# A change to a kernel

A Trainium2 kernel in raw Bass. Each change is traced through the code before it is run; then its result is given, and at the end why.

## The inputs

The reference program's inputs, by name, type and shape:

~~~text
x: float32 [4, 512, 128]
ctx_1024: float32 [4, 32, 128]
L0_xattn_Wq: float32 [128, 128]
L0_xattn_Wk: float32 [128, 128]
L0_xattn_Wv: float32 [128, 128]
L0_xattn_gru_wih: float32 [384, 128]
L0_xattn_gru_whh: float32 [384, 128]
L0_xattn_gru_bih: float32 [384]
L0_xattn_gru_bhh: float32 [384]
L0_xattn_slot_norm_w: float32 [128]
L0_xattn_input_norm_w: float32 [128]
L0_ffn_Wg: float32 [128, 8]
L0_ffn_W1: float32 [8, 128, 512]
L0_ffn_W2: float32 [8, 512, 128]
~~~

## The kernel

This version passes the check below. Parts that the changes do not touch are left out, as marked.

~~~python
import concourse.bass as bass
from concourse import mybir
from contextlib import ExitStack
def slot_attention_and_switch_ffn(
    nc: bass.Bass,
    x: bass.AP,
    ctx_in: bass.AP,
    Wq: bass.AP,
    Wk: bass.AP,
    Wv: bass.AP,
    wih: bass.AP,
    whh: bass.AP,
    bih: bass.AP,
    bhh: bass.AP,
    slot_w: bass.AP,
    input_w: bass.AP,
    Wg: bass.AP,
    W1: bass.AP,
    W2: bass.AP,
    out: bass.AP,
):
# ... lines 22 to 27 stand in the diff
    P = 128
    B, N, D = x.shape
    M = ctx_in.shape[1]
    G3 = wih.shape[0]
    E = Wg.shape[1]
    H = W1.shape[2]
    CAP = N // E
    NG = 2
    BG = B // NG
    C = N // P
    CG = BG * C
    J = H // P
    NP = E // 2
    KG = BG * M
    NH = N // 2
# ... lines 43 to 46 left out
    HALVES = ITERS * NG
    EPS_RMS = 1e-6
    EPS_ATT = 1e-6
    EPS_LN = 1e-5
# ... lines 51 to 56 stand in the diff
            return ctx.enter_context(nc.sbuf_tensor(name, shape, dt))
        def sem(name):
            return ctx.enter_context(nc.semaphore(name))
        def sems(name, n):
            return [sem(f"{name}{i}") for i in range(n)]
        x_tok = sb("x_tok", [P, B * C, D])
        xn_tok = sb("xn_tok", [P, B * C, D])
        xT = sb("xT", [P, B, N])
        h = sb("h", [P, B, N])
        h2 = sb("h2", [P, B, N])
        Wq_t = sb("Wq_t", [P, D])
        bias_rows = sb("bias_rows", [6, D])
        norm_rows = sb("norm_rows", [2, D])
        cols = sb("cols", [P, 8])
        half_b = sb("half_b", [P, 3])
        Wg_t = sb("Wg_t", [P, E])
        Wg_c = sb("Wg_c", [P, E])
        WkvT = sb("WkvT", [P, 2, D])
# ... lines 75 to 79 left out
        VW = [sb(f"VW{b}", [P, G3]) for b in range(B)]
        W1_t = sb("W1_t", [P, E, H])
        W2_t = sb("W2_t", [P, E, J, D])
        ident = sb("ident", [P, P])
        ident_r = sb("ident_r", [P, P], f32r)
        center = sb("center", [P, P])
        mean_w = sb("mean_w", [P, M])
        fold = sb("fold", [P, P])
# ... lines 88 to 94 stand in the diff
        mv = sb("mv", [P, B * C, 2])
        rstd = sb("rstd", [P, B * C])
        gelu_one = sb("gelu_one", [P, 1])
        nmr = sb("nmr", [P, B * C])
# ... lines 99 to 115 left out
        z_b = sb("z_b", [P, B, N])
        q_b = sb("q_b", [P, B, N])
        n_b = sb("n_b", [P, B, N])
        d_b = sb("d_b", [P, B, N])
        wih_t = n_b[:, 0, 0:G3].rearrange("p (a d) -> p a d", d=D)
        whh_t = n_b[:, 1, 0:G3].rearrange("p (a d) -> p a d", d=D)
        Wk_t, Wv_t = n_b[:, 2, 0:D], n_b[:, 2, D:2 * D]
        ctx_t, ctx_n, ctx_sq = (n_b[:, 3, k * D:(k + 1) * D] for k in range(3))
        v4 = q_b[:, :, 0:P]
        lg = sb("lg", [P, B * C, E])
        lmax = sb("lmax", [P, B * C])
        lex = sb("lex", [P, B * C, E])
        lsum = sb("lsum", [P, B * C])
        gate = sb("gate", [P, B * C])
        first = sb("first", [P, B * C, E])
        fmax = sb("fmax", [P, B * C])
        mask = sb("mask", [P, B * C, E], bf16)
        mpos = sb("mpos", [P, B * C, E])
        posr = sb("posr", [P, B * C])
# ... lines 135 to 158 stand in the diff
        gate_bank = [ps[:, 2 * i:2 * i + 2, :] for i in range(BG)]
        RV = [a[:, :, 0:NH] for a in gate_bank]
        HV = [a[:, :, NH:N] for a in gate_bank]
# ... lines 162 to 171 stand in the diff
        vw_bank = [bank[1], bank[6], bank[5], bank[0]]
# ... lines 173 to 185 stand in the diff
            sem(n) for n in ("xstat", "xmv", "xrstd", "xnorm", "xnT", "hinit", "xTp", "xTc"))
        cssq, crho, cnorm, wtr, wtr_c, kv_p, kv_c, m_p, m_c, vw_p, vw_c, hb_set = (
            sem(n) for n in ("cssq", "crho", "cnorm", "wtr", "wtr_c", "kv_p", "kv_c", "m_p", "m_c", "vw_p", "vw_c", "hb_set"))
        names = ["h_ready", "sq", "ms", "msT", "mse", "rho", "rhoT", "smax", "nmax", "exp", "einv",
                 "den", "denT", "denc", "deni", "rdT", "attn", "omax", "fmx", "fold",
                 "rh", "xn", "zp", "tr", "hn", "hb", "q", "tz", "zh", "n", "c"]
        S = [{k: sem(f"{k}_{'AB'[g]}") for k in names} for g in range(NG)]
        x2T, x2P, x2st, x2mv, x2rs, x2nm, x2ln, x2c, xhi, xlv = (
# ... lines 194 to 202 stand in the diff
        def halves(a):
            return a.rearrange("p (f n) -> p f n", f=2)
        @block.sync
        def _(sp):
            def load_x(b):
                sp.dma_start(x_tok[:, b * C:(b + 1) * C, :],
# ... lines 209 to 211 left out
            sp.dma_start(Wq_t[:, :], Wq).then_inc(wq_in, 16)
            sp.dma_start(whh_t[:, :, :], whh.rearrange("(a p) d -> p a d", p=P)).then_inc(whh_in, 16)
            sp.dma_start(bias_rows[0:3, :], bih.rearrange("(a d) -> a d", d=D)).then_inc(bias_in, 16)
            sp.dma_start(bias_rows[3:6, :], bhh.rearrange("(a d) -> a d", d=D)).then_inc(bias_in, 16)
            sp.dma_start(Wg_t[:, :], Wg).then_inc(wg_in, 16)
            sp.dma_start(wih_t[:, :, :], wih.rearrange("(a p) d -> p a d", p=P)).then_inc(wih_in, 16)
            load_x(2)
            load_x(3)
# ... lines 220 to 234 stand in the diff
            nc.gpsimd.memset(tri[:, :], 1.0).then_inc(pool_set, 1)
            pool.wait_ge(pool_set, 2)
            nc.gpsimd.affine_select(out=ident[:, :], in_=ident[:, :], compare_op=ALU.not_equal, fill=1.0,
                                    base=0, pattern=[[-1, P]], channel_multiplier=1).then_inc(pool_set, 1)
# ... lines 239 to 246 stand in the diff
            pool.wait_ge(dve_set, 3)
            pool.wait_ge(cssq, 1)
            nc.gpsimd.tensor_scalar(rho_c[:, :], ssq[:, :], 1.0 / D, EPS_RMS, ALU.mult, ALU.add).then_inc(crho, 1)
            pool.wait_ge(crho, 1)
            nc.gpsimd.tensor_tensor(rho_c[:, :], rho_c[:, :], mhalf[:, 0:1], ALU.pow).then_inc(crho, 1)
            def x_rstd(b):
                cs = slice(b * C, (b + 1) * C)
                pool.wait_ge(xmv, (b + 1) * C)
                nc.gpsimd.tensor_scalar(rstd[:, cs], mv[:, cs, 1], 1.0, EPS_LN, ALU.mult, ALU.add).then_inc(xrstd, 1)
                pool.wait_ge(xrstd, 2 * b + 1)
                nc.gpsimd.tensor_tensor(rstd[:, cs], rstd[:, cs], mhalf[:, 0:C], ALU.pow).then_inc(xrstd, 1)
            x_rstd(0)
            x_rstd(1)
            pool.wait_ge(pool_set, 4)
            for k in range(2):
                nc.gpsimd.tensor_copy(fold[:, k * KG:(k + 1) * KG], ident[:, 0:KG]).then_inc(fold_set, 1)
            pool.wait_ge(fold_set, 2)
            for k in range(2):
                nc.gpsimd.tensor_tensor(fold[:, k * KG:(k + 1) * KG], fold[:, k * KG:(k + 1) * KG],
                                        ident[:, KG:P], ALU.add).then_inc(fold_set, 1)
            def rho_step(g, t):
                s = S[g]
                pool.wait_ge(s["msT"], t + 1)
                nc.gpsimd.tensor_scalar(mse[g][:, :], msT[g][:, :].rearrange("p (j q) -> p j q", q=SQ)[:, :, 0],
                                        1.0, EPS_RMS, ALU.mult, ALU.add).then_inc(s["mse"], 1)
                pool.wait_ge(s["mse"], t + 1)
                nc.gpsimd.tensor_tensor(rho[g][:, :], mse[g][:, :], mhalf[:, 0:NB], ALU.pow).then_inc(s["rho"], 1)
            def x2_rstd(b):
                cs = slice(b * C, (b + 1) * C)
                pool.wait_ge(x2mv, (b + 1) * C)
                nc.gpsimd.tensor_scalar(rstd[:, cs], mv[:, cs, 1], 1.0, EPS_LN, ALU.mult, ALU.add).then_inc(x2rs, 1)
# ... lines 278 to 283 stand in the diff
            for half in range(HALVES - 1):
                ot, og = divmod(half + 1, NG)
                rho_step(og, ot)
            for b in range(B):
                x2_rstd(b)
            def fetch_rows(b):
                for n in range(b * C, (b + 1) * C):
                    nc.gpsimd.indirect_dma_start(
# ... lines 292 to 302 stand in the diff
            act.dma_start(norm_rows[0:1, :], slot_w.rearrange("(a d) -> a d", d=D)).then_inc(norms_in, 16)
            act.dma_start(norm_rows[1:2, :], input_w.rearrange("(a d) -> a d", d=D)).then_inc(norms_in, 16)
            act.dma_start(Wk_t[:, :], Wk).then_inc(wkv_in, 16)
            act.dma_start(Wv_t[:, :], Wv).then_inc(wkv_in, 16)
            act.wait_ge(pool_set, 4)
            nc.scalar.activation(ident_r[:, :], ident[:, :], ACT.Copy)
            def x_out(b):
                act.wait_ge(xTp, b + 1)
                nc.scalar.activation(xT[:, b, :], (x_bank[b] if b < 2 else late_x_bank[b - 2])[:, :],
                                     ACT.Copy).then_inc(xTc, 1)
# ... lines 313 to 315 left out
            nc.scalar.activation(WkvT[:, :, :], bank[0][:, 0:2 * P].rearrange("p (a d) -> p a d", d=D),
                                 ACT.Copy).then_inc(wtr_c, 1)
            act.wait_ge(kv_p, 1)
            nc.scalar.activation(kT[:, :], bank[0][:, 0:B * M], ACT.Copy).then_inc(kv_c, 1)
            def square(g, i, t):
                s, b = S[g], batch(g, i)
                act.wait_ge(s["h_ready"], BG * t + i + 1)
                nc.scalar.activation(h2[:, b, :], h[:, b, :], ACT.Square, scale=0.5).then_inc(s["sq"], 1)
            def first_slots(b):
                act.wait_ge(xnT, b + 1)
                nc.scalar.activation(h[:, b, :], x_bank[b][:, :], ACT.Copy, scale=2.0).then_inc(S[b // BG]["h_ready"], 1)
            def vw_out(k):
                b = VW_ORDER[k]
                act.wait_ge(vw_p, k + 1)
                nc.scalar.activation(VW[b][:, :], vw_bank[b][:, 0:G3], ACT.Copy).then_inc(vw_c, 1)
# ... lines 331 to 336 left out
            nc.scalar.activation(whhT[:, 2 * D:G3], bank[1][:, 2 * D:G3], ACT.Copy, scale=0.25).then_inc(wtr_c, 1)
            nc.scalar.activation(cols[:, 0:6], bank[1][:, G3:G3 + 6], ACT.Copy).then_inc(wtr_c, 1)
            def wih_out():
                act.wait_ge(wtr, 5)
                nc.scalar.activation(wihT[:, :], bank[2][:, 0:G3], ACT.Copy).then_inc(wtr_c, 1)
            def exps(g, t):
                s = S[g]
                act.wait_ge(s["nmax"], t + 1)
                nc.scalar.activation(ex[g][:, :], sc[g][:, :], ACT.Exp, bias=nmax[g][:, 0:1],
                                     accum_out=esum[g][:, 0:1]).then_inc(s["exp"], 1)
            def reset(g, i, t):
                s, b, k = S[g], batch(g, i), BG * t + i + 1
                act.wait_ge(s["rh"], k)
                nc.scalar.activation(halves(r_b[:, b, :]), RV[i], ACT.Tanh, bias=half_b[:, 0:1],
                                     scale=0.5).then_inc(s["tr"], 1)
            def bias_n(g, i, t):
                s, k = S[g], BG * t + i + 1
                act.wait_ge(s["hn"], k)
                nc.scalar.activation(HV[i], HV[i], ACT.Identity, bias=half_b[:, 2:3]).then_inc(s["hb"], 1)
            def update(g, i, t):
                s, b, k = S[g], batch(g, i), BG * t + BG - i
                act.wait_ge(s["zp"], k)
                nc.scalar.activation(halves(z_b[:, b, :]), ZV[i], ACT.Tanh, bias=half_b[:, 1:2],
                                     scale=0.5).then_inc(s["tz"], 1)
            def candidate(g, i, t):
                s, b, k = S[g], batch(g, i), BG * t + i + 1
# ... lines 363 to 376 stand in the diff
                act.wait_ge(x2ln, (b + 1) * C)
                nc.scalar.activation(x_hi[:, cs, :], xln[:, cs, :], ACT.Copy).then_inc(xhi, 1)
# ... lines 379 to 392 stand in the diff
            wih_out()
            vw_out(0)
            vw_out(1)
# ... lines 396 to 405 left out
            for half in range(HALVES - 1):
                t, g = divmod(half, NG)
                ot, og = divmod(half + 1, NG)
# ... lines 409 to 435 left out
            gate_exp(0)
            gelu_table()
            dispatched_out(0)
            dispatched_out(1)
# ... lines 440 to 446 stand in the diff
                    nc.scalar.activation(hid[s % 2][:, e, :, :],
                                         hid_bank[e][:, :].rearrange("p (j s) -> p j s", j=J),
                                         ACT.Gelu_apprx_tanh).then_inc(hidC, 1)
            def y_out(s):
                act.wait_ge(yP, s + 1)
# ... lines 452 to 472 stand in the diff
            x2_norm(3)
            x_high(3)
            y_out(1)
            gelu(3)
            y_out(2)
# ... lines 478 to 499 stand in the diff
            v.memset(mean_w[:, :], 1.0 / D).then_inc(dve_set, 1)
            v.memset(ones_b[:, :], 1.0).then_inc(dve_set, 1)
            v.memset(mhalf[:, :], -0.5).then_inc(dve_set, 1)
            dve.wait_ge(pool_set, 4)
            v.tensor_scalar(center[:, :], ident[:, :], -1.0 / D, None, ALU.add).then_inc(dve_set, 1)
            dve.wait_ge(ctx_in_s, 16)
            v.tensor_tensor_reduce(out=ctx_sq[:, :], in0=ctx_t[:, :], in1=ctx_t[:, :], scale=1.0, scalar=0.0,
                                   op0=ALU.mult, op1=ALU.add, accum_out=ssq[:, 0:1]).then_inc(cssq, 1)
            def x_stats(b):
                dve.wait_ge(x_in[b], 16)
                for c in range(b * C, (b + 1) * C):
                    v.bn_stats(stats[:, c, :], x_tok[:, c, :]).then_inc(xstat, 1)
                for c in range(b * C, (b + 1) * C):
                    dve.wait_ge(xstat, c + 1)
                    v.bn_aggr(mv[:, c, :], stats[:, c, :]).then_inc(xmv, 1)
            def x_norm(b):
                dve.wait_ge(xrstd, 2 * b + 2)
                for c in range(b * C, (b + 1) * C):
                    v.tensor_scalar(xn_tok[:, c, :], x_tok[:, c, :], mv[:, c, 0:1], rstd[:, c:c + 1],
                                    ALU.subtract, ALU.mult).then_inc(xnorm, 1)
            x_stats(0)
            dve.wait_ge(crho, 2)
            v.tensor_scalar(ctx_n[:, :], ctx_t[:, :], rho_c[:, 0:1], None, ALU.mult).then_inc(cnorm, 1)
            dve.wait_ge(wtr, 1)
            v.tensor_copy(cols[:, 6:8], bank[3][:, 0:2]).then_inc(m_c, 1)
# ... lines 525 to 527 left out
            v.tensor_scalar(PnT[:, :], bank[3][:, 0:P], cols[:, 7:8], None, ALU.mult).then_inc(m_c, 1)
# ... lines 529 to 593 left out
            def kept_slots(g, i, t):
                s, b, k = S[g], batch(g, i), BG * t + i + 1
                dve.wait_ge(s["tz"], BG * t + BG - i)
                v.scalar_tensor_tensor(out=d_b[:, b, :], in0=z_b[:, b, :], scalar=1.0, in1=h[:, b, :],
                                       op0=ALU.add, op1=ALU.mult).then_inc(s["zh"], 1)
            def weigh_n(g, i, t):
# ... lines 600 to 602 left out
                v.scalar_tensor_tensor(out=n_b[:, b, :], in0=z_b[:, b, :], scalar=-1.0, in1=n_b[:, b, :],
                                       op0=ALU.add, op1=ALU.mult).then_inc(s["c"], 1)
            def new_slots(g, i, t):
# ... lines 606 to 608 left out
                v.scalar_tensor_tensor(out=h[:, b, :], in0=d_b[:, b, :], scalar=0.5, in1=n_b[:, b, :],
                                       op0=ALU.mult, op1=ALU.subtract).then_inc(s["h_ready"], 1)
            def final_x(b):
# ... lines 612 to 614 left out
                v.scalar_tensor_tensor(out=xT[:, b, :], in0=h[:, b, :], scalar=0.5, in1=xT[:, b, :],
                                       op0=ALU.mult, op1=ALU.add).then_inc(x2T, 1)
            def half_biases():
                dve.wait_ge(wtr_c, 3)
                v.tensor_tensor(half_b[:, 0:2], cols[:, 0:2], cols[:, 3:5], ALU.add).then_inc(hb_set, 1)
                dve.wait_ge(hb_set, 1)
                v.tensor_scalar(half_b[:, 0:2], half_b[:, 0:2], 0.5, None, ALU.mult).then_inc(hb_set, 1)
                v.tensor_scalar(half_b[:, 2:3], cols[:, 5:6], 0.5, None, ALU.mult).then_inc(hb_set, 1)
# ... lines 623 to 629 stand in the diff
            def x2_shift(b):
                cs = slice(b * C, (b + 1) * C)
                dve.wait_ge(x2rs, 2 * b + 2)
                v.scalar_tensor_tensor(out=nmr[:, cs], in0=mv[:, cs, 0], scalar=-1.0, in1=rstd[:, cs],
                                       op0=ALU.mult, op1=ALU.mult).then_inc(x2nm, 1)
            def x_low(b):
                cs = slice(b * C, (b + 1) * C)
                dve.wait_ge(xhi, b + 1)
                v.tensor_tensor(x_lo[:, cs, :], xln[:, cs, :], x_hi[:, cs, :].bitcast(f32),
                                ALU.subtract).then_inc(xlv, 1)
            def wide(a, cs):
                return a[:, cs].unsqueeze(2).broadcast_to([P, cs.stop - cs.start, E])
            def choices(g):
                return choice_bank[g][:, 0:CG * E].rearrange("p (c e) -> p c e", e=E)
            def choose(g):
                cs = slice(g * CG, (g + 1) * CG)
                dve.wait_ge(lgP, BG * (g + 1))
                v.reduce_max(lmax[:, cs], choices(g), AX).then_inc(lmx, 1)
                dve.wait_ge(lmx, g + 1)
                v.tensor_tensor(lg[:, cs, :], choices(g), wide(lmax, cs), ALU.subtract).then_inc(dl, 1)
                dve.wait_ge(dl, g + 1)
                v.scalar_tensor_tensor(out=first[:, cs, :], in0=lg[:, cs, :], scalar=0.0, in1=rev[:, :, :],
                                       op0=ALU.is_ge, op1=ALU.mult).then_inc(fi, 1)
                dve.wait_ge(fi, g + 1)
                v.reduce_max(fmax[:, cs], first[:, cs, :], AX).then_inc(fm, 1)
                dve.wait_ge(fm, g + 1)
                v.tensor_tensor(mask[:, cs, :], first[:, cs, :], wide(fmax, cs), ALU.is_equal).then_inc(mk, 1)
            def place(g):
# ... lines 658 to 675 stand in the diff
                    v.tensor_scalar(disp[:, b % 2, c, :], slot_iota[:, :], slot[:, b * C + c:b * C + c + 1], None,
                                    ALU.is_equal).then_inc(dsp, 1)
            def scale_logits(g):
                cs = slice(g * CG, (g + 1) * CG)
                dve.wait_ge(x2rs, 2 * BG * (g + 1))
                v.tensor_tensor(lg[:, cs, :], lg[:, cs, :], wide(rstd, cs), ALU.mult).then_inc(gl, 1)
# ... lines 682 to 690 stand in the diff
            x_stats(3)
            spread_rho(0, 0)
            scaled_scores(0, 0)
# ... lines 694 to 701 left out
            for half in range(HALVES - 1):
                t, g = divmod(half, NG)
                ot, og = divmod(half + 1, NG)
# ... lines 705 to 738 left out
            scale_logits(0)
            x_low(1)
            weigh_n(g, 1, t)
            new_slots(g, 0, t)
            final_x(2)
# ... lines 744 to 814 stand in the diff
            tr = nc.tensor.transpose
            def keep_clock(n, to=2):
                for _ in range(n):
                    mm(bank[to][:, 0:N], ones_b[:, :], ones_b[:, 0:1].broadcast_to([P, N]), start=True, stop=True)
            pe.wait_ge(dve_set, 2)
            keep_clock(7)
            pe.wait_ge(pool_set, 4)
            def x_T(b):
# ... lines 823 to 825 left out
                to = x_bank[b] if b < 2 else late_x_bank[b - 2]
                for c in range(C):
                    last = tr(to[:, c * P:(c + 1) * P], x_tok[:, b * C + c, :], ident[:, :])
                last.then_inc(xTp, 1)
            def norm_T(b):
# ... lines 831 to 837 left out
                for c in range(C):
                    last = tr(x_bank[b][:, c * P:(c + 1) * P], xn_tok[:, b * C + c, :], ident[:, :])
                last.then_inc(xnT, 1)
# ... lines 841 to 887 left out
            def mean_squares(g, t):
# ... lines 889 to 892 left out
                for hf, i in HS:
                    b, p = batch(g, i), hf * KG + i * M
                    last = mm(ms_ps[p:p + M, :], mean_w[:, :], h2[:, b, hf * NH:(hf + 1) * NH],
# ... lines 896 to 902 left out
            def denominators(g, t):
                s = S[g]
                pe.wait_ge(s["einv"], t + 1)
                for k in range(P // M):
                    rows = slice(k * M, (k + 1) * M)
                    last = mm(den_ps[rows, :], einv[g][rows, 0:1].broadcast_to([M, M]), ex[g][rows, :],
# ... lines 909 to 922 left out
            def slots_n(g, i, t):
                s, b = S[g], batch(g, i)
                for hf in range(2):
                    last = mm(HV[i][:, hf, :], whhT[:, 2 * P:3 * P], h[:, b, hf * NH:(hf + 1) * NH], start=False,
# ... lines 927 to 944 left out
            def attn_gate(g, i, gate, to):
                b = batch(g, i)
                for hf in range(2):
                    p = hf * KG + i * M
                    last = mm(to[:, hf, :], VW[b][p:p + M, gate * P:(gate + 1) * P], attn[g][p:p + M, :],
# ... lines 950 to 963 left out
            def x2_back(b):
                if b < 2:
                    pe.wait_ge(S[1]["tz"], BG * ITERS)
                pe.wait_ge(x2T, b + 1)
                for c in range(C):
                    last = tr(back2_bank[b][:, c * P:(c + 1) * P], xT[:, b, c * P:(c + 1) * P], ident[:, :])
                last.then_inc(x2P, 1)
            def logits(b):
                g, i = divmod(b, BG)
# ... lines 973 to 979 stand in the diff
                last.then_inc(lgP, 1)
            def positions(g):
                pe.wait_ge(mk, g + 1)
                to = choice_bank[g][:, 0:CG * E].rearrange("p (b c) -> p b c", b=BG)
                of = mask[:, g * CG:(g + 1) * CG, :].rearrange("p (b c) e -> p b (c e)", b=BG)
                for k in range(1, C):
# ... lines 986 to 1000 stand in the diff
                else:
                    pe.wait_ge(x2c, B)
                for part in (x_hi, x_lo):
                    pe.wait_ge(xhi if part is x_hi else xlv, b + 1)
                    for c in range(C):
                        if part is x_hi:
                            pe.wait_ge(dsp, b * C + c + 1)
                        last = mm(disp_bank[b][:, :], part[:, b * C + c, :], disp[:, b % 2, c, :],
                                  start=(c == 0 and part is x_hi), stop=(c == C - 1 and part is x_lo))
                last.then_inc(xeP, 1)
            pe.wait_ge(m_c, 3)
            pe.wait_ge(kv_c, 2)
            def wih_T():
                pe.wait_ge(wih_in, 16)
                for a in range(3):
                    last = tr(bank[2][:, a * P:(a + 1) * P], wih_t[:, a, :], ident[:, :])
                last.then_inc(wtr, 1)
# ... lines 1018 to 1066 left out
            keep_clock(2, to=7)
            positions(0)
            keep_clock(12, to=7)
            dispatch(0)
            dispatch(1)
            def up(s):
                g, k = divmod(s, NP)
                for e in range(2):
                    ex_ = 2 * k + e
                    n = 2 * s + e
                    if n >= 2:
                        pe.wait_ge(hidC, n - 1)
                    rhs = xe[:, ex_, BG * g:BG * (g + 1), :].rearrange("p b c -> p (b c)")
                    for j in range(J):
                        last = mm(hid_bank[e][:, j * BG * CAP:(j + 1) * BG * CAP],
                                  W1_t[:, ex_, j * P:(j + 1) * P], rhs, start=True, stop=True)
                    last.then_inc(hidP, 1)
            def down(s):
# ... lines 1085 to 1129 stand in the diff
            down(1)
            up(3)
            down(2)
# ... lines 1133 to 1155 stand in the diff
def kernel(**inputs):
    import numpy as _np
    import concourse.bacc as _bacc
    from concourse import mybir as _mybir
# ... lines 1160 to 1162 left out
    for name in _INS:
        a = _np.ascontiguousarray(inputs[name])
        arrays[f"in_{name}_dram"] = a
        args.append(nc.dram_tensor(f"in_{name}_dram", a.shape, _mybir.dt.from_np(a.dtype), kind="ExternalInput").ap())
    shape = tuple(inputs["x"].shape)
    args.append(nc.dram_tensor("out_0_dram", shape, _mybir.dt.float32, kind="ExternalOutput").ap())
# ... lines 1169 to 1171 left out
~~~

## The check

Each version is built for the chip and then run in the instruction-level simulator with its race detector on. The run must end, and the outputs must be finite and agree with the reference within bounds. A version can fail by a data race, a semaphore race, a deadlock, NaN or inf, wrong values, a read of memory that it has not written, or a refusal by the build. The simulator fills memory that was never written with NaN and refuses most reads of bytes that still belong to an earlier tile. The race detector takes semaphore waits and drains, with what follows from them, as order. Queue order serves between TensorE's matmuls and transposes, except in the row-tile case below; on another engine it does not order a compute instruction's write after an earlier compute instruction's read, whatever the distance. It also counts as data races, when nothing orders them, two engines on one PSUM bank and 32-partition quadrant, reads included; two matmuls from different row tiles of one tiling mode into one bank and quadrant; and two Pool instructions in which different Q7 cores both read or both write the same 16 partitions, the cores being counted from each operand's start partition. A wait on an engine's compute instruction covers its earlier compute instructions. Most reads of SBUF or PSUM bytes last written under another tensor's name are refused, padding included.

## Change 1, to the kernel above

~~~diff
--- before.py
+++ after.py
@@ -22,6 +22,7 @@
     f32 = mybir.dt.float32
     f32r = mybir.dt.float32r
     bf16 = mybir.dt.bfloat16
+    u32 = mybir.dt.uint32
     ALU = mybir.AluOpType
     ACT = mybir.ActivationFunctionType
     AX = mybir.AxisListType.X
@@ -51,6 +52,9 @@
     SCALE = float(D) ** -0.5
     STEPS = NG * NP
     DROPPED = 1024.0
+    ROW = D + 2
+    GATE_AT, TOKEN_AT = D, D + 1
+    NO_TOKEN = 4096
     ctx = ExitStack()
     with ctx:
         def sb(name, shape, dt=f32):
@@ -88,7 +92,6 @@
         tri = sb("tri", [P, P], bf16)
         ones_b = sb("ones_b", [P, P], bf16)
         slot_iota = sb("slot_iota", [P, N])
-        pair_iota = sb("pair_iota", [P, NP])
         rev = sb("rev", [P, CG, E])
         mhalf = sb("mhalf", [P, B * C])
         stats = sb("stats", [P, B * C, 6])
@@ -135,24 +138,22 @@
         over = sb("over", [P, B * C])
         slot0 = sb("slot0", [P, B * C])
         slot = sb("slot", [P, B * C])
-        slot_r = sb("slot_r", [P, B * C], f32r)
         x_hi = sb("x_hi", [P, B * C, D], f32r)
         x_lo = sb("x_lo", [P, B * C, D], f32r)
         disp = sb("disp", [P, 2, C, N], f32r)
-        comb = [sb(f"comb{k}", [P, B, N], f32r) for k in range(2)]
         y_sb = sb("y_sb", [P, NP, BG, D])
         y_tok = sb("y_tok", [P, CG, D])
-        row_of = sb("row_of", [P, CG], mybir.dt.uint32)
+        row_of = sb("row_of", [P, B * C], u32)
         y_rows = nc.dram_tensor("y_rows", [BG * E * CAP, D], f32)
-        y_hi = sb("y_hi", [P, 2, B, D], f32r)
-        y_lo = sb("y_lo", [P, 2, B, D], f32r)
-        x2_tok = xn_tok
+        x2_row = sb("x2_row", [P, CG, ROW])
+        slot_row = sb("slot_row", [P, NP, BG, ROW])
+        no_token = sb("no_token", [P, ROW])
+        slot_rows = nc.dram_tensor("slot_rows", [BG * E * CAP, ROW], f32)
+        x2 = [xn_tok[:, n, :] if n < CG else x2_row[:, n - CG, 0:D] for n in range(B * C)]
         xln = x_tok
-        srow = q_b
         hid = [a[:, 0:BG, :].rearrange("p b n -> p (b n)").rearrange("p (e j s) -> p e j s", e=2, j=J)
                for a in (r_b, z_b)]
         xe = h2[:, :, :].rearrange("p b n -> p (b n)").rearrange("p (e b c) -> p e b c", e=E, b=B)
-        oT = d_b
         res = h
         ps = ctx.enter_context(nc.psum_tensor("ps", [P, 8, N], f32))
         bank = [ps[:, i, :] for i in range(8)]
@@ -162,10 +163,8 @@
         ZV = [ps[:, 2 * (BG + i):2 * (BG + i) + 2, 0:NH] for i in range(BG)]
         sc_ps, ms_ps = bank[4][:, NH:N], bank[5][:, NH:N]
         sum_ps, den_ps = bank[6][:, NH:NH + 1], bank[7][:, NH:N]
-        acc_bank = [bank[4], bank[5]]
         back2_bank = [bank[4], bank[5], bank[0], bank[1]]
-        choice_bank = [bank[6], bank[0]]
-        row_bank = [bank[4], bank[5]]
+        choice_bank = [bank[6], bank[4]]
         disp_bank = [bank[2], bank[3], bank[0], bank[1]]
         x_bank = [bank[6], bank[7], bank[2], bank[3]]
         late_x_bank = [bank[1], bank[0]]
@@ -173,13 +172,16 @@
         VW_ORDER = [0, 3, 1, 2]
         hid_bank = [bank[2], bank[3]]
         y_bank = [bank[6], bank[7]]
-        back_bank = [bank[0], bank[1], bank[2], bank[3]]
+        y2_bank = [bank[4], bank[5]]
         x_in = sems("x_in", B)
         ctx_in_s, wkv_in, wq_in, wih_in, whh_in = (sem(n) for n in ("ctx_ld", "wkv_ld", "wq_ld", "wih_ld", "whh_ld"))
         norms_in, bias_in, wg_in = sem("norms_ld"), sem("bias_ld"), sem("wg_ld")
         w1_in, w2_in = sem("w1_ld"), sem("w2_ld")
         out_done = sem("out_done")
         ysb, y_put, idx, y_zero = (sem(n) for n in ("ysb", "y_put", "idx", "y_zero"))
+        marks, cleared, kept_out, yB, rs, rows_out_done = (
+            sem(n) for n in ("marks", "cleared", "kept_out", "yB", "rs", "rows_out_done"))
+        tok_put, slot_got = sems("tok_put", BG), sems("slot_got", BG)
         y_got = sems("y_got", BG)
         pool_set, dve_set, fold_set = (sem(n) for n in ("pool_set", "dve_set", "fold_set"))
         xstat, xmv, xrstd, xnorm, xnT, hinit, xTp, xTc = (
@@ -194,9 +196,8 @@
             sem(n) for n in ("x2T", "x2P", "x2st", "x2mv", "x2rs", "x2nm", "x2ln", "x2c", "xhi", "xlv"))
         lgP, lmx, dl, gl, lx, ls, gt, fi, fm, mk, posP, pl = (
             sem(n) for n in ("lgP", "lmx", "dl", "gl", "lx", "ls", "gt", "fi", "fm", "mk", "posP", "pl"))
-        dsp, xeP, xeC, srP, srC, cmb, hidP, hidC, yP, yh, yl, accP, accD, oTs, oTv, backP, go, fin = (
-            sem(n) for n in ("dsp", "xeP", "xeC", "srP", "srC", "cmb", "hidP", "hidC", "yP", "yh", "yl",
-                             "accP", "accD", "oTs", "oTv", "backP", "go", "fin"))
+        dsp, xeP, xeC, hidP, hidC, yP, fin, sg = (
+            sem(n) for n in ("dsp", "xeP", "xeC", "hidP", "hidC", "yP", "fin", "sg"))
         block = ctx.enter_context(nc.Block())
         def batch(g, i):
             return BG * g + i
@@ -220,15 +221,27 @@
             sp.wait_ge(wih_in, 16)
             sp.dma_start(W1_t[:, :, :], W1.rearrange("e d h -> d e h")).then_inc(w1_in, 16)
             sp.dma_start(W2_t[:, :, :, :], W2.rearrange("e (j p) d -> p e j d", p=P)).then_inc(w2_in, 16)
+            sp.wait_ge(marks, 3)
+            sp.dma_start(slot_rows.ap().rearrange("(k p) d -> p k d", p=P),
+                         no_token[:, :].unsqueeze(1).broadcast_to([P, BG * NP, ROW])).then_inc(cleared, 16)
+            for b in range(BG, B):
+                sp.wait_ge(x2c, b + 1)
+                sp.dma_start(out[b].rearrange("(c p) d -> p c d", p=P),
+                             x2_row[:, (b - BG) * C:(b - BG + 1) * C, 0:D]).then_inc(kept_out, 16)
             for k in range(NP):
                 sp.wait_ge(ysb, k + 1)
                 sp.dma_start(y_rows.ap().rearrange("(i k p) d -> k p i d", i=BG, p=P)[k],
                              y_sb[:, k, :, :]).then_inc(y_put, 16)
-            for b in range(B):
-                sp.wait_ge(fin, (C, 2 * C, 3 * C, 3 * C + 1)[b])
+            for i in range(BG):
+                sp.wait_ge(tok_put[i], 16 * C)
+                sp.dma_start(slot_row[:, :, i, :],
+                             slot_rows.ap().rearrange("(i k p) d -> i p k d", i=BG, p=P)[i]).then_inc(slot_got[i], 16)
+            for b in range(BG):
+                sp.wait_ge(fin, (b + 1) * C)
                 sp.dma_start(out[b].rearrange("(c p) d -> p c d", p=P),
                              res[:, b, :].rearrange("p (c d) -> p c d", d=D)).then_inc(out_done, 16)
-            sp.wait_ge(out_done, 16 * B)
+            sp.wait_ge(out_done, 16 * BG)
+            sp.wait_ge(rows_out_done, 16 * BG * NP)
         @block.gpsimd
         def _(pool):
             nc.gpsimd.memset(ident[:, :], 0.0).then_inc(pool_set, 1)
@@ -239,8 +252,6 @@
             nc.gpsimd.affine_select(out=tri[:, :], in_=tri[:, :], compare_op=ALU.is_gt, fill=0.0,
                                     base=0, pattern=[[1, P]], channel_multiplier=-1).then_inc(pool_set, 1)
             nc.gpsimd.iota(slot_iota[:, :], [[1, N]], base=0, channel_multiplier=0,
-                           allow_small_or_imprecise_dtypes=True).then_inc(pool_set, 1)
-            nc.gpsimd.iota(pair_iota[:, :], [[P, NP]], base=0, channel_multiplier=1,
                            allow_small_or_imprecise_dtypes=True).then_inc(pool_set, 1)
             nc.gpsimd.iota(rev[:, :, :], [[0, CG], [-1, E]], base=E, channel_multiplier=0,
                            allow_small_or_imprecise_dtypes=True).then_inc(pool_set, 1)
@@ -278,6 +289,11 @@
                 pool.wait_ge(x2rs, 2 * b + 1)
                 nc.gpsimd.tensor_tensor(rstd[:, cs], rstd[:, cs], mhalf[:, 0:C], ALU.pow).then_inc(x2rs, 1)
             nc.gpsimd.memset(y_tok[:, :, :], 0.0).then_inc(y_zero, 1)
+            nc.gpsimd.iota(x2_row[:, :, TOKEN_AT].bitcast(u32), [[P, CG]], base=BG * N,
+                           channel_multiplier=1).then_inc(marks, 1)
+            nc.gpsimd.memset(no_token[:, 0:TOKEN_AT], 0.0).then_inc(marks, 1)
+            nc.gpsimd.iota(no_token[:, TOKEN_AT:ROW].bitcast(u32), [[0, 1]], base=NO_TOKEN,
+                           channel_multiplier=1).then_inc(marks, 1)
             rho_step(0, 0)
             x_rstd(2)
             x_rstd(3)
@@ -292,11 +308,35 @@
                         out=y_tok[:, n, :], out_offset=None, in_=y_rows.ap(),
                         in_offset=bass.IndirectOffsetOnAxis(ap=row_of[:, n:n + 1], axis=0),
                         bounds_check=BG * E * CAP - 1, oob_is_err=False).then_inc(y_got[b], 16)
+            def file_tokens(b):
+                for n in range(b * C, (b + 1) * C):
+                    nc.gpsimd.indirect_dma_start(
+                        out=slot_rows.ap(), out_offset=bass.IndirectOffsetOnAxis(ap=row_of[:, n:n + 1], axis=0),
+                        in_=x2_row[:, n - CG, :], in_offset=None,
+                        bounds_check=BG * E * CAP - 1, oob_is_err=False).then_inc(tok_put[b - BG], 16)
+            def send_rows(s, i):
+                k = s - NP
+                pool.wait_ge(rs, BG * k + i + 1)
+                nc.gpsimd.indirect_dma_start(
+                    out=out.rearrange("b n d -> (b n) d"),
+                    out_offset=bass.IndirectOffsetOnAxis(ap=slot_row[:, k, i, TOKEN_AT:ROW].bitcast(u32), axis=0),
+                    in_=y_sb[:, k, i, :], in_offset=None,
+                    bounds_check=B * N - 1, oob_is_err=False).then_inc(rows_out_done, 16)
+            pool.wait_ge(cleared, 16)
+            pool.wait_ge(x2c, B)
+            pool.wait_ge(gt, 2)
+            pool.wait_ge(idx, BG)
+            file_tokens(2)
+            file_tokens(3)
             pool.wait_ge(y_zero, 1)
-            pool.wait_ge(idx, BG)
+            pool.wait_ge(idx, B)
             pool.wait_ge(y_put, 16 * NP)
             fetch_rows(0)
             fetch_rows(1)
+            pool.wait_ge(kept_out, 16 * BG)
+            for s in range(NP, STEPS):
+                send_rows(s, 0)
+                send_rows(s, 1)
         @block.scalar
         def _(act):
             act.dma_start(ctx_t[:, :], ctx_in.rearrange("b m d -> (b m) d")).then_inc(ctx_in_s, 16)
@@ -363,14 +403,14 @@
                 act.wait_ge(s["xn"], k)
                 nc.scalar.activation(halves(n_b[:, b, :]), HV[i], ACT.Tanh, bias=cols[:, 2:3]).then_inc(s["n"], 1)
             def x2_out(b):
-                cs = slice(b * C, (b + 1) * C)
                 act.wait_ge(x2P, b + 1)
-                nc.scalar.activation(x2_tok[:, cs, :], back2_bank[b][:, :].rearrange("p (c d) -> p c d", d=D),
+                to = xn_tok[:, b * C:(b + 1) * C, :] if b < BG else x2_row[:, b * C - CG:(b + 1) * C - CG, 0:D]
+                nc.scalar.activation(to, back2_bank[b][:, :].rearrange("p (c d) -> p c d", d=D),
                                      ACT.Copy).then_inc(x2c, 1)
             def x2_norm(b):
                 act.wait_ge(x2nm, b + 1)
                 for c in range(b * C, (b + 1) * C):
-                    nc.scalar.activation(xln[:, c, :], x2_tok[:, c, :], ACT.Identity, bias=nmr[:, c:c + 1],
+                    nc.scalar.activation(xln[:, c, :], x2[c], ACT.Identity, bias=nmr[:, c:c + 1],
                                          scale=rstd[:, c:c + 1]).then_inc(x2ln, 1)
             def x_high(b):
                 cs = slice(b * C, (b + 1) * C)
@@ -379,14 +419,14 @@
             def gate_exp(g):
                 cs = slice(g * CG, (g + 1) * CG)
                 act.wait_ge(gl, g + 1)
-                nc.scalar.activation(lex[:, cs, :], lg[:, cs, :], ACT.Exp).then_inc(lx, 1)
+                if g == 0:
+                    nc.scalar.activation(lex[:, cs, :], lg[:, cs, :], ACT.Exp).then_inc(lx, 1)
+                else:
+                    nc.scalar.activation(lex[:, cs, :], lg[:, cs, :], ACT.Tanh, scale=0.5).then_inc(lx, 1)
             def dispatched_out(b):
                 act.wait_ge(xeP, b + 1)
                 nc.scalar.activation(xe[:, :, b, :], disp_bank[b][:, :].rearrange("p (e c) -> p e c", c=CAP),
                                      ACT.Copy).then_inc(xeC, 1)
-            def rows_out(b):
-                act.wait_ge(srP, b - BG + 1)
-                nc.scalar.activation(srow[:, b, :], row_bank[b % BG][:, :], ACT.Copy).then_inc(srC, 1)
             def gelu_table():
                 act.wait_ge(dve_set, 3)
                 nc.scalar.activation(gelu_one[:, :], mhalf[:, 0:1], ACT.Gelu_apprx_tanh)
@@ -440,7 +480,9 @@
             def gelu(s):
                 if s == 1:
                     act.wait_ge(x2T, B)
-                if s >= 2:
+                if s >= NP + 2:
+                    act.wait_ge(yB, BG * (s - NP - 1))
+                elif s >= 2:
                     act.wait_ge(yP, s - 1)
                 for e in range(2):
                     act.wait_ge(hidP, 2 * s + e + 1)
@@ -452,21 +494,12 @@
                 nc.scalar.activation(y_sb[:, s, :, :],
                                      y_bank[s % 2][:, 0:BG * D].rearrange("p (b d) -> p b d", d=D),
                                      ACT.Copy).then_inc(ysb, 1)
-            def y_high(s):
-                act.wait_ge(yP, s + 1)
-                if s >= NP + 2:
-                    act.wait_ge(accP, s - NP - 1)
-                nc.scalar.activation(y_hi[:, s % 2, 0:BG, :],
-                                     y_bank[s % 2][:, 0:BG * D].rearrange("p (b d) -> p b d", d=D),
-                                     ACT.Copy).then_inc(yh, 1)
-            def summed_out(b):
-                act.wait_ge(accD, b - BG + 1)
-                nc.scalar.activation(oT[:, b, :], acc_bank[b % BG][:, :], ACT.Copy).then_inc(oTs, 1)
             x2_out(2)
             gelu(0)
             x2_out(3)
             gelu(1)
             y_out(0)
+            gate_exp(1)
             x2_norm(2)
             gelu(2)
             x_high(2)
@@ -478,22 +511,8 @@
             y_out(3)
             dispatched_out(2)
             dispatched_out(3)
-            rows_out(2)
-            rows_out(3)
-            gelu(4)
             for s in range(NP, STEPS):
-                if s + 1 < STEPS:
-                    gelu(s + 1)
-                else:
-                    gate_exp(1)
-                y_high(s)
-            summed_out(2)
-            act.wait_ge(gt, 2)
-            act.wait_ge(backP, B - BG)
-            for c in range(C):
-                n = (B - 1) * C + c
-                nc.scalar.activation(oT[:, B - 1, c * P:(c + 1) * P], back_bank[B - 1][:, c * P:(c + 1) * P],
-                                     ACT.Copy, scale=gate[:, n:n + 1]).then_inc(go, 1)
+                gelu(s)
         @block.vector
         def _(dve):
             v = nc.vector
@@ -623,7 +642,7 @@
             def x2_stats(b):
                 dve.wait_ge(x2c, b + 1)
                 for c in range(b * C, (b + 1) * C):
-                    v.bn_stats(stats[:, c, :], x2_tok[:, c, :]).then_inc(x2st, 1)
+                    v.bn_stats(stats[:, c, :], x2[c]).then_inc(x2st, 1)
                 for c in range(b * C, (b + 1) * C):
                     dve.wait_ge(x2st, c + 1)
                     v.bn_aggr(mv[:, c, :], stats[:, c, :]).then_inc(x2mv, 1)
@@ -658,18 +677,17 @@
                 cs = slice(g * CG, (g + 1) * CG)
                 dve.wait_ge(posP, g + 1)
                 v.tensor_tensor(mpos[:, cs, :], choices(g), mask[:, cs, :], ALU.mult).then_inc(pl, 1)
-                dve.wait_ge(pl, 6 * g + 1)
+                dve.wait_ge(pl, 5 * g + 1)
                 v.reduce_sum(posr[:, cs], mpos[:, cs, :], AX).then_inc(pl, 1)
-                dve.wait_ge(pl, 6 * g + 2)
+                dve.wait_ge(pl, 5 * g + 2)
                 v.tensor_scalar(over[:, cs], posr[:, cs], float(CAP), DROPPED, ALU.is_ge, ALU.mult).then_inc(pl, 1)
                 v.scalar_tensor_tensor(out=slot0[:, cs], in0=fmax[:, cs], scalar=-float(CAP), in1=posr[:, cs],
                                        op0=ALU.mult, op1=ALU.add).then_inc(pl, 1)
-                dve.wait_ge(pl, 6 * g + 4)
+                dve.wait_ge(pl, 5 * g + 4)
                 v.scalar_tensor_tensor(out=slot[:, cs], in0=slot0[:, cs], scalar=float(CAP * E), in1=over[:, cs],
                                        op0=ALU.add, op1=ALU.add).then_inc(pl, 1)
-                dve.wait_ge(pl, 6 * g + 5)
-                v.tensor_copy(slot_r[:, cs], slot[:, cs]).then_inc(pl, 1)
             def dispatch_hot(b):
+                dve.wait_ge(pl, 5 * (b // BG + 1))
                 if b >= 2:
                     dve.wait_ge(xeP, b - 1)
                 for c in range(C):
@@ -682,9 +700,17 @@
             def gates(g):
                 cs = slice(g * CG, (g + 1) * CG)
                 dve.wait_ge(lx, g + 1)
+                if g == 1:
+                    v.tensor_scalar(first[:, cs, :], lex[:, cs, :], -1.0, 1.0, ALU.mult, ALU.add).then_inc(sg, 1)
+                    dve.wait_ge(sg, 1)
+                    v.reciprocal(first[:, cs, :], first[:, cs, :]).then_inc(sg, 1)
+                    dve.wait_ge(sg, 2)
+                    v.scalar_tensor_tensor(out=lex[:, cs, :], in0=lex[:, cs, :], scalar=1.0, in1=first[:, cs, :],
+                                           op0=ALU.add, op1=ALU.mult).then_inc(sg, 1)
+                    dve.wait_ge(sg, 3)
                 v.reduce_sum(lsum[:, cs], lex[:, cs, :], AX).then_inc(ls, 1)
                 dve.wait_ge(ls, g + 1)
-                v.reciprocal(gate[:, cs], lsum[:, cs]).then_inc(gt, 1)
+                v.reciprocal(gate[:, cs] if g == 0 else x2_row[:, :, GATE_AT], lsum[:, cs]).then_inc(gt, 1)
             half_biases()
             squares(0, 0)
             x_stats(2)
@@ -744,71 +770,51 @@
             new_slots(g, 1, t)
             final_x(3)
             gates(0)
-            def combine_hot(s):
-                g, k = divmod(s, NP)
-                if k >= 2:
-                    dve.wait_ge(accP, k - 1)
-                for b in range(BG * g, BG * (g + 1)):
-                    dve.wait_ge(srC, b - BG + 1)
-                    v.tensor_scalar(comb[s % 2][:, b, :], srow[:, b, :], pair_iota[:, k:k + 1], None,
-                                    ALU.is_equal).then_inc(cmb, 1)
-            def y_low(s):
-                dve.wait_ge(yh, s - NP + 1)
-                if s >= NP + 2:
-                    dve.wait_ge(accP, s - NP - 1)
-                v.tensor_tensor(y_lo[:, s % 2, 0:BG, :],
-                                y_bank[s % 2][:, 0:BG * D].rearrange("p (b d) -> p b d", d=D),
-                                y_hi[:, s % 2, 0:BG, :].bitcast(f32), ALU.subtract).then_inc(yl, 1)
-            def source_rows(i):
-                cs = slice(i * C, (i + 1) * C)
-                dve.wait_ge(pl, 5)
-                v.tensor_scalar(row_of[:, cs], slot[:, cs], float(i * E * CAP), None, ALU.add).then_inc(idx, 1)
+            def source_rows(b):
+                cs = slice(b * C, (b + 1) * C)
+                dve.wait_ge(pl, 5 * (b // BG + 1))
+                v.tensor_scalar(row_of[:, cs], slot[:, cs], float((b % BG) * E * CAP), None, ALU.add).then_inc(idx, 1)
             def gated_rows(b):
                 dve.wait_ge(y_got[b], 16 * C)
                 for n in range(b * C, (b + 1) * C):
                     c = n - b * C
                     v.scalar_tensor_tensor(out=res[:, b, c * D:(c + 1) * D], in0=y_tok[:, n, :],
-                                           scalar=gate[:, n:n + 1], in1=x2_tok[:, n, :],
+                                           scalar=gate[:, n:n + 1], in1=x2[n],
                                            op0=ALU.mult, op1=ALU.add).then_inc(fin, 1)
-            def gated_out(b):
-                dve.wait_ge(backP, b - BG + 1)
-                for c in range(C):
-                    n = b * C + c
-                    v.scalar_tensor_tensor(out=res[:, b, c * D:(c + 1) * D], in0=back_bank[b][:, c * D:(c + 1) * D],
-                                           scalar=gate[:, n:n + 1], in1=x2_tok[:, n, :],
-                                           op0=ALU.mult, op1=ALU.add).then_inc(fin, 1)
-            source_rows(0)
-            source_rows(1)
+            def finished_rows(s, i):
+                k = s - NP
+                dve.wait_ge(yB, BG * k + i + 1)
+                dve.wait_ge(slot_got[i], 16)
+                v.scalar_tensor_tensor(out=y_sb[:, k, i, :], in0=(y2_bank if i == 1 else y_bank)[s % 2][:, i * D:(i + 1) * D],
+                                       scalar=slot_row[:, k, i, GATE_AT:GATE_AT + 1], in1=slot_row[:, k, i, 0:D],
+                                       op0=ALU.mult, op1=ALU.add).then_inc(rs, 1)
             x2_stats(2)
             x2_stats(3)
             choose(1)
             x2_shift(2)
             x2_shift(3)
+            scale_logits(1)
             place(1)
+            source_rows(2)
+            source_rows(3)
+            gates(1)
             dispatch_hot(2)
             x_low(2)
             dispatch_hot(3)
             x_low(3)
-            scale_logits(1)
-            combine_hot(4)
-            combine_hot(5)
-            y_low(4)
-            y_low(5)
-            combine_hot(6)
+            source_rows(0)
+            source_rows(1)
+            dve.wait_ge(y_put, 16 * NP)
             dve.wait_ge(gt, 1)
+            finished_rows(NP, 0)
+            finished_rows(NP, 1)
             gated_rows(0)
-            y_low(6)
-            combine_hot(7)
+            finished_rows(NP + 1, 0)
+            finished_rows(NP + 1, 1)
             gated_rows(1)
-            y_low(7)
-            gates(1)
-            dve.wait_ge(accD, BG)
-            v.tensor_copy(oT[:, B - 1, :], acc_bank[BG - 1][:, :]).then_inc(oTv, 1)
-            dve.wait_ge(gt, 2)
-            gated_out(B - 2)
-            dve.wait_ge(go, C)
-            v.tensor_tensor(res[:, B - 1, :], oT[:, B - 1, :],
-                            x2_tok[:, (B - 1) * C:B * C, :].rearrange("p c d -> p (c d)"), ALU.add).then_inc(fin, 1)
+            for s in range(NP + 2, STEPS):
+                finished_rows(s, 0)
+                finished_rows(s, 1)
         @block.tensor
         def _(pe):
             mm = nc.tensor.matmul
@@ -973,7 +979,8 @@
                 if g == 0:
                     pe.wait_ge(S[1]["tz"], BG * ITERS)
                 else:
-                    pe.wait_ge(x2c, BG + 1)
+                    pe.wait_ge(x2c, BG)
+                    pe.wait_ge(x2T, b + 1)
                 for c in range(C):
                     last = mm(choice_bank[g][:, (i * C + c) * E:(i * C + c + 1) * E], xT[:, b, c * P:(c + 1) * P],
                               Wg_c[:, :], start=True, stop=True)
@@ -986,15 +993,6 @@
                     mm(to[:, :, k * E:C * E], ones_b[:, :], of[:, :, 0:(C - k) * E], start=(k == 1),
                        stop=False, skip_group_check=True)
                 mm(to, tri[:, :], of, start=False, stop=True, skip_group_check=True).then_inc(posP, 1)
-            def slot_rows(b):
-                g = b // BG
-                pe.wait_ge(pl, 6 * g + 6)
-                pe.wait_ge(x2c, BG)
-                for c in range(C):
-                    last = mm(row_bank[b % BG][:, c * P:(c + 1) * P],
-                              slot_r[:, b * C + c:b * C + c + 1].broadcast_to([P, P]),
-                              ident_r[:, :], start=True, stop=True)
-                last.then_inc(srP, 1)
             def dispatch(b):
                 if b < BG:
                     pe.wait_ge(S[1]["n"], BG * ITERS)
@@ -1085,45 +1083,29 @@
                 k = s % NP
                 pe.wait_ge(hidC, 2 * (s + 1))
                 if s >= NP + 2:
-                    pe.wait_ge(yl, s - NP - 1)
+                    pe.wait_ge(rs, BG * (s - NP - 1))
                 elif s >= 2:
                     pe.wait_ge(ysb, s - 1)
                 for i in range(BG):
+                    to = y2_bank if s >= NP and i == 1 else y_bank
                     for j in range(J):
                         for e in range(2):
-                            last = mm(y_bank[s % 2][e * CAP:(e + 1) * CAP, i * D:(i + 1) * D],
+                            last = mm(to[s % 2][e * CAP:(e + 1) * CAP, i * D:(i + 1) * D],
                                       hid[s % 2][:, e, j, i * CAP:(i + 1) * CAP], W2_t[:, 2 * k + e, j, :],
                                       start=(j == 0), stop=(j == J - 1))
-                last.then_inc(yP, 1)
-            def combine(s):
-                g, k = divmod(s, NP)
-                pe.wait_ge(yl, k + 1)
-                for i in range(BG):
-                    pe.wait_ge(cmb, BG * k + i + 1)
-                    for part in (y_hi, y_lo):
-                        last = mm(acc_bank[i][:, :], part[:, s % 2, i, :], comb[s % 2][:, BG * g + i, :],
-                                  start=(k == 0 and part is y_hi), stop=(k == NP - 1 and part is y_lo))
-                    if k == NP - 1:
-                        last.then_inc(accD, 1)
-                    elif i == BG - 1:
-                        last.then_inc(accP, 1)
-            def back(b):
-                if b == B - 1:
-                    pe.wait_ge(oTv, 1)
-                else:
-                    pe.wait_ge(oTs, b - BG + 1)
-                for c in range(C):
-                    last = tr(back_bank[b][:, c * P:(c + 1) * P], oT[:, b, c * P:(c + 1) * P], ident[:, :])
-                last.then_inc(backP, 1)
+                    if s >= NP:
+                        last.then_inc(yB, 1)
+                if s < NP:
+                    last.then_inc(yP, 1)
             pe.wait_ge(w1_in, 16)
             pe.wait_ge(w2_in, 16)
             x2_back(2)
             pe.wait_ge(xeC, BG)
             up(0)
             x2_back(3)
-            up(1)
             logits(2)
             logits(3)
+            up(1)
             down(0)
             positions(1)
             up(2)
@@ -1133,23 +1115,15 @@
             down(3)
             dispatch(2)
             dispatch(3)
-            slot_rows(2)
-            slot_rows(3)
             pe.wait_ge(xeC, B)
             up(4)
             up(5)
             down(4)
             up(6)
             down(5)
-            combine(4)
             up(7)
             down(6)
-            combine(5)
             down(7)
-            combine(6)
-            combine(7)
-            back(2)
-            back(3)
 _INS = ["x", "ctx_1024", "L0_xattn_Wq", "L0_xattn_Wk", "L0_xattn_Wv", "L0_xattn_gru_wih", "L0_xattn_gru_whh",
         "L0_xattn_gru_bih", "L0_xattn_gru_bhh", "L0_xattn_slot_norm_w", "L0_xattn_input_norm_w",
         "L0_ffn_Wg", "L0_ffn_W1", "L0_ffn_W2"]
~~~

### Trace

1. Hunks in diff order.
 - Names: `u32`, `ROW`=130, `GATE_AT`=128, `TOKEN_AT`=129, `NO_TOKEN`=4096.
 - Buffers: `pair_iota`, `slot_r`, `comb`, `y_hi`, `y_lo`, `srow`, `oT` go. `x2_row`, `slot_row`, `no_token` and DRAM `slot_rows` come, and `row_of` grows.
 - Banks: `choice_bank[1]` moves from 0 to 4; `y2_bank` is 4, 5.
 - Semaphores: `marks`, `cleared`, `kept_out`, `yB`, `rs`, `rows_out_done`, `tok_put`, `slot_got`, `sg` come; eleven go.
 - SP: clears `slot_rows`, writes `out[2:4]` from x2, fetches `slot_row`.
 - Pool: marks, `file_tokens`, `send_rows`.
 - ACT: group 1 gates by Tanh; `y_high` and the tail go.
 - DVE: `pl` has 5 per group; `finished_rows` comes.
 - PE: logits earlier, `yB` in `down`, combine and back go.

2. Sizes. `KG:P` added to `0:KG` gives KG=64, so BG=2 and M=32. B=4, N=512, C=4, CG=8, E=8, NP=4, CAP=64. Freed per partition: `comb` 16384, `y_hi` and `y_lo` 8192 bytes. Added: 4160+4160+520+32. SBUF shrinks. Semaphores: eleven removed, eleven added.

3. Is every byte of the marker row written? `memset(no_token[:, 0:TOKEN_AT])` covers columns 0 to 128, and the iota covers column 129 with 4096+p. SP waits `marks` 3, the last of the three. The clear has shape [128, 8, 130] on both sides, which is 1024 rows. `x2_row` token values are 1024+128n+p, for n=0 to 7: batch 3 starts at n=4 with 1536=3·512. Right.

4. Slots. `slot = CAP*(E - fmax) + pos + over`, so expert e at position q gives 64e+q; a dropped token gets 1024 or more. `row_of` adds (b%2)·512, and `bounds_check` is 1023, so kept rows fit and dropped ones are skipped. Rows are unique within a batch, and batches use disjoint halves, which meets the Trainium skill's DMA page demand that scatter indices be unique.

5. `pl` counts: mpos, posr, over, slot0, slot are five. Group 1 waits 6, 7, 9; `dispatch_hot(2)` and `source_rows(2)` wait 10. They agree.

6. Does `file_tokens` read complete rows? It waits `cleared` 16 (this carries `marks` 3), `x2c` 4, `gt` 2 and `idx` 2. DVE runs `source_rows(2)`, `(3)` first, so `idx` 2 means those. The gate column comes from `reciprocal(... x2_row[:, :, GATE_AT], lsum[:, cs])`, [128, 8] on both sides. All 130 columns are written.

7. Gate arithmetic: t=tanh(x/2); first=1−t, then its reciprocal, then lex=(t+1)/(1−t)=exp(x). Since x is at most 0, 1−t lies in [1, 2]. Each dependent step waits `sg` 1, 2, 3, then `ls` 2. Does the write to `first` overtake the earlier DVE reads by `reduce_max` and the mask? `place(1)` waits `posP` 2, and `positions(1)` waits `mk` 2; the mask comes after both reads. Ordered.

8. Bank 4 as `choice_bank[1]`. Its prior user is `x2_back(0)`, read by `x2_out(0)`. `logits(2)` waits `x2c` 2 and `x2T` 3. `positions(1)` waits `mk` 2, after all choice reads. `x2_out(2)` and `(3)` read banks 0 and 1, so neither collides. `down(4)` overwrites bank 4 for i=1: PE has passed `dispatch(2)`, which waits `dsp`, issued after `place(1)` finished its bank reads. Bank 5's last earlier reader is `x2_out(1)`, also covered by `x2c`.

9. Steps 4 to 7. `down(4)` waits `ysb` 3 (bank 6 read by `y_out(2)`); `down(5)` waits `ysb` 4; `down(6)` waits `rs` 2; `down(7)` waits `rs` 4. `finished_rows(4,0)` reads bank 6 at `yB` 1 while PE writes i=1 into bank 4: different banks. `finished_rows(5,0)` reads bank 7 at `yB` 3. While it runs, PE may write bank 5, then after `rs` 2 bank 6. `finished_rows(4,1)` reads bank 4 columns 128 to 256, where PE wrote. No bank meets two engines.

10. `hid` reuse: `gelu(4)` waits `yP` 3, `gelu(5)` `yP` 4, which is the final value with `if s < NP`. `gelu(6)` waits `yB` 2 and `gelu(7)` `yB` 4, the completions of `down(4)` and `down(5)`. `up(6)` waits `hidC` 11, supplied by `gelu(5)`, which needs only `yP` 4 and `hidP`. No cycle.

11. Does the early gate chain deadlock? ACT's `gate_exp(1)` waits `gl` 2. DVE reaches `scale_logits(1)` after `choose(1)` (`lgP` 4) and `x2_shift(3)` (`x2rs` 8). PE issues both logits after `up(0)` and `x2_back(3)`, and these need `xeC` 2 and `x2T` 4. ACT has already done `x2_out(3)`, so `x2c` 4 exists. `y_out(0)` needs `down(0)`, fed by `gelu(1)`. `place(1)` needs `positions(1)`, queued just after `down(0)`. All advance.

12. Cross-queue tail. SP takes `ysb` 4, then `tok_put[0]` 64. Pool files tokens before waiting `y_put` 64, so SP is fed. DVE waits `y_put` 64 before overwriting `y_sb`, closing the write after the DMA read. `tok_put[i]` totals 4·16=64, so the wait is for all four. Pool waits `kept_out` 32 before sending; `rows_out_done` ends at 8·16=128, and SP waits 128. `fin` gives 4 and 8.

13. `slot_row` layout: DRAM row i·512+k·128+p; slot 64e+q gives k=e//2, p=64(e%2)+q, the partitions `e * CAP` that `down` writes. Output is y·gate+x2, sent to the token row. Empty slots carry index 4096+p, above 2047, and are skipped; dropped tokens keep the x2 written by `kept_out`. The index travels as raw bits through plain copies. `send_rows` waits `rs`, and DVE had waited `slot_got[i]`.

14. Are concurrent indirect DMAs races? Eight scatters into `slot_rows` can be in flight together, batch 3 scatters may overlap the read of half 0, and SP writes `out[0:2]` beside `send_rows`. By actual rows they are disjoint. If the detector took the whole destination of a scatter, they would conflict; the Trainium skill does not say. The same holds for the gate column written beside the `kept_out` read of columns 0 to 127: the bytes differ.

15. `pool_set` now ends at 6. Printed waits go to 4; left-out lines might wait higher, which cannot be judged. `x_norm` waits `xrstd`, from Pool instructions after the iotas, so DVE sees `rev` and `slot_iota`.

16. Weighing: no printed line fails. The riskiest access is the `y_sb` overwrite with its scatter to `out`, closed by `dve.wait_ge(y_put, 16 * NP)`, `pool.wait_ge(kept_out, 16 * BG)` and the `rs` wait. The remaining doubt is how scatters are counted by the detector, and the bitcast of strided columns. The forecast is a pass.

Verdict before the run: it passes the check (chance of passing: 77 in 100).

### Result

The version passed the check. It also gave the right result on a Trainium2 chip.

## Why change 1 passed

A near version failed with a data race:

~~~text
PsumBankConflict: PSUM bank conflict (core 0): DVE READ(ps) and the earlier PE WRITE(ps) both use PSUM bank 6, partitions 0-31, and nothing orders them: the earlier instruction is PE instruction #495 and engine DVE is only synchronized with PE instructions through #488.
Prior Instruction I-1787 :  PE Matmult out=[dt.float32@ps_set+3200:[[4096, 64], [1, 128]]] in=[dt.float32@W2_t_set+384:[[4096, 128], [1, 128]], dt.float32@r_b_set+448:[[2048, 128], [1, 64]]] start_tensor_calc=False stop_tensor_calc=True tile_size=(128, 64) tile_position=(0, 0) 
[cut]
~~~

From that version to this one:

~~~diff
--- before.py
+++ after.py
@@ -173,4 +173,5 @@
         hid_bank = [bank[2], bank[3]]
         y_bank = [bank[6], bank[7]]
+        y2_bank = [bank[4], bank[5]]
         x_in = sems("x_in", B)
         ctx_in_s, wkv_in, wq_in, wih_in, whh_in = (sem(n) for n in ("ctx_ld", "wkv_ld", "wq_ld", "wih_ld", "whh_ld"))
@@ -785,5 +786,5 @@
                 dve.wait_ge(yB, BG * k + i + 1)
                 dve.wait_ge(slot_got[i], 16)
-                v.scalar_tensor_tensor(out=y_sb[:, k, i, :], in0=y_bank[s % 2][:, i * D:(i + 1) * D],
+                v.scalar_tensor_tensor(out=y_sb[:, k, i, :], in0=(y2_bank if i == 1 else y_bank)[s % 2][:, i * D:(i + 1) * D],
                                        scalar=slot_row[:, k, i, GATE_AT:GATE_AT + 1], in1=slot_row[:, k, i, 0:D],
                                        op0=ALU.mult, op1=ALU.add).then_inc(rs, 1)
@@ -1087,7 +1088,8 @@
                     pe.wait_ge(ysb, s - 1)
                 for i in range(BG):
+                    to = y2_bank if s >= NP and i == 1 else y_bank
                     for j in range(J):
                         for e in range(2):
-                            last = mm(y_bank[s % 2][e * CAP:(e + 1) * CAP, i * D:(i + 1) * D],
+                            last = mm(to[s % 2][e * CAP:(e + 1) * CAP, i * D:(i + 1) * D],
                                       hid[s % 2][:, e, j, i * CAP:(i + 1) * CAP], W2_t[:, 2 * k + e, j, :],
                                       start=(j == 0), stop=(j == J - 1))
~~~

The code splits step s ≥ 4 of `down` into two signals. `yB` rises after the i=0 matmuls, while PE goes straight on to i=1, and `finished_rows(s, 0)` starts DVE on the first value.

In the near version both halves lay in `y_bank[s % 2]`. The message shows PE writing `ps+3200`, which is 6·512+128, so bank 6, i=1. `W2_t+384` is expert 0, j=3, and `r_b+448` is j=3, i=1. DVE was synchronized only through #488, the last i=0 matmul. #495 is the seventh matmul of i=1 (e=0, j=3). The message does not name the DVE instruction; likely it is `finished_rows(4, 0)`, since steps 0 to 3 are read by ACT.

The deciding rule is the PSUM page's and the check's: two engines may not be on one bank and quadrant at once, even at disjoint columns. Here `to = y2_bank if s >= NP and i == 1 else y_bank` puts i=1 in bank 4 or 5, and the DVE read picks the same bank.

Reuse two steps later is held by `pe.wait_ge(rs, BG * (s - NP - 1))`, that is `rs` 2 and 4. Steps below 4 keep both halves in one bank safely, because `yP` rises only after both.

The trace in hindsight. The forecast was right. Step 9 decided it: "different banks" for the early read beside the i=1 write, with `rs` 2 and 4 for reuse; step 8 cleared the old contents of banks 4 and 5.

Step 11 is false in "`down(0)`, fed by `gelu(1)`": `down(0)` waits `hidC` 2, which the two increments of `gelu(0)` supply. The absence of a cycle stands.

Step 16 ranked the `y_sb` overwrite above the bank split, where the near version broke. Step 14 left open how the detector counts scatters, and step 16 the strided bitcast; the pass settles both for this check. Step 15 rested partly on left-out lines for `pool_set`.

To carry over. When a completion signal is split so that another engine starts on one half of a TensorE result, check that the half still being written lies in another PSUM bank (or quadrant), not merely in other columns.
